# A change to a kernel

A Trainium2 kernel in raw Bass. Each change is traced through the code before it is run; then its result is given, and at the end why.

## The inputs

From the reference program:

~~~python
kernel_name = 'mk_conv_seq_d2_conv_nchw64_r2_2a6a9c'
~~~

The reference program's inputs, by name, type and shape:

~~~text
x: float32 [8, 32, 128, 128]
L0_conv_conv_w: float32 [72, 32]
L0_conv_bn_gamma: float32 [72]
L0_conv_bn_beta: float32 [72]
L0_conv_bn_mean: float32 [72]
L0_conv_bn_var: float32 [72]
L0_conv_lamb_l: float32 [32]
L0_conv_lamb_h: float32 [32]
L0_conv_inside_all: float32 [32, 1, 1]
L1_conv_w1: float32 [32, 32, 20, 20]
~~~

## The kernel

This version passes the check below. Parts that the changes do not touch are left out, as marked.

~~~python
from contextlib import ExitStack
import numpy as np
import concourse.bass as bass
from concourse import mybir
N, C, H = 8, 32, 128
MODES = 20
GROUPS, TAPS = 8, 9
J, Q, S = 4, 3, 2
SQ = S * Q
NP = SQ * 2 * J + 2 * J
NU = 2 * MODES + 4
NEDGE = 2 * (S * MODES + 1)
NDATA = SQ * NU + 2 * NEDGE
KT = TAPS + 1
KROWS = KT * J
PLANE = SQ * MODES
ND, NA, NB = 2 * PLANE, 3 * SQ * 8, 4 * PLANE
NTERM = 9
HALF = 33
NW = 2 * HALF
NF = 21 * 2
TRIPLES = 11
# ... lines 23 to 29 stand in the diff
O_BT = O_BAS + 3 * PLANE
O_TW = O_BT + N * N
O_LH = O_TW + NW
NC128 = O_LH + 3 * H
O_TAB = 0
O_MA = ND + NA + NB
O_MB, O_MC = O_MA + H, O_MA + 2 * H
O_PICK = O_MA + 3 * H
NC40 = O_PICK + GROUPS * TAPS
P_L, P_H, P_IN = 0, C, 2 * C
P_GAMMA = 3 * C
P_BETA, P_MEAN, P_VAR = P_GAMMA + GROUPS, P_GAMMA + 2 * GROUPS, P_GAMMA + 3 * GROUPS
NPAR = P_GAMMA + 4 * GROUPS
def frequency(s, j, q):
    a = min(Q * j + q, MODES // 2)
# ... lines 45 to 47 left out
def gaussian():
    k = np.exp(-0.5 * np.arange(-REACH, REACH + 1, dtype=np.float32) ** 2)
    return (k / k.sum()).astype(np.float64)
def blur_matrix(n):
    k = gaussian()
    m = np.zeros((n, n))
    for o in range(n):
        for i in range(2 * REACH + 1):
            m[o, min(max(o + i - REACH, 0), n - 1)] += k[i]
    return m
def constants():
# ... lines 59 to 87 left out
    for j in range(J):
        for s in range(S):
            for q in range(Q):
                a = frequency(s, j, q)
                ea = np.exp(1j * th * a)
                for b in range(MODES):
# ... lines 94 to 105 left out
                    if a == 0 and bb == 0:
                        d[TAPS, j, 0, s, q, b] = 1
                for di in (-1, 0, 1):
                    for dj in (-1, 1):
                        t, r = (di + 1) * 3 + dj + 1, (0 if dj < 0 else 1)
                        parts = [(r, ea ** di), (2 + r, -1j * ea ** di)]
                        if di:
                            parts.append((4 + (0 if di < 0 else 2) + r, 1 if di < 0 else ea))
                        for k, z in parts:
                            m = ([z, -1j * z * np.conj(ea), -z * np.conj(ea)] if dj < 0
                                 else [-1j * np.conj(ea) * z, z, 1j * z])
                            f[t, j, :, s, q, k] = np.real(m)
    table = np.concatenate([d.reshape(KROWS, ND), f.reshape(KROWS, NA), e.reshape(KROWS, NB)], 1)
    kept = np.concatenate([np.arange(HALF), np.arange(H - HALF, H)])
    tw = np.zeros((2, 2, BPAD, H))
    for b in range(MODES):
# ... lines 122 to 128 stand in the diff
        for a in range(MODES + 1):
            lh[s, s * NF + 2 * a] = rows @ np.cos(th * h * a)
            lh[s, s * NF + 2 * a + 1] = rows @ np.sin(th * h * a)
    wide = np.zeros((128, NC128), np.float32)
    pair = np.zeros((2, H // 2, 2, 2, NP))
    for i in range(2):
        pair[i, :, :, i] = lt.reshape(H // 2, 2, NP)
    wide[:, O_LT:O_RU] = pair.reshape(H, 4 * NP)
    wide[:, O_RU:O_RE] = ru.reshape(H, -1)
    wide[:, O_RE:O_BAS] = re
    wide[:, O_BAS:O_BT] = basis.reshape(1, -1)
    wide[:, O_BT:O_TW] = blur_matrix(N).T.reshape(1, -1)
    wide[:, O_TW:O_LH] = tw
    wide[:, O_LH:] = lh.transpose(1, 0, 2).reshape(128, -1)
# ... lines 143 to 150 left out
def hartley_conv_kernel(nc, x, wide, narrow, params, conv_wt, mix_w, out):
# ... lines 152 to 154 left out
    AX = mybir.AxisListType
    HC = C // 2
    G1 = 8
    NG1 = C // G1
    def view(ap, *dims):
        return bass.AP(tensor=ap.tensor, offset=ap.offset, ap=[ap.ap[0], *[list(d) for d in dims]])
    def from_(n, least):
        return not isinstance(n, int) or n >= least
    ctx = ExitStack()
    with ctx:
        def sb(name, shape):
            return ctx.enter_context(nc.sbuf_tensor(name, shape, fp32))
# ... lines 167 to 181 stand in the diff
        gain = sb("gain", [KROWS, 3, C])
        pick = sb("pick", [KROWS, GROUPS, TAPS])
        kb_mul = sb("kb_mul", [KROWS, 128])
        kb_add = sb("kb_add", [KROWS, 128])
        kb_tmp = sb("kb_tmp", [KROWS, 128])
        kb = sb("kb", [KROWS, 128])
        lf_all = sb("lf_all", [KROWS, GROUPS * TAPS])
        lf = sb("lf", [KROWS, GROUPS])
        lf_bn = sb("lf_bn", [KROWS, GROUPS])
        lf_tanh = sb("lf_tanh", [KROWS, GROUPS])
# ... lines 192 to 203 stand in the diff
        ps = ctx.enter_context(nc.psum_tensor("ps", [128, 8, 512], fp32))
# ... lines 205 to 276 stand in the diff
                    pe.wait_ge(coef_used, m)
# ... lines 278 to 299 stand in the diff
                pe.wait_ge(pool_done, n + 1)
                if from_(n, 1):
                    pe.wait_ge(k_step, (n - 1) * K_LINKS + 1)
# ... lines 303 to 327 stand in the diff
                    for s in range(S):
                        last = nc.tensor.matmul(
                            view(ps[q * C:(q + 1) * C, b // 8, at:at + 1], (1, 2 * J * N)),
                            w_sb[:, (s * Q + q) * MODES + b, :],
                            mixin[:, q * MODES + b, :, 1 - s:3 - s, :], start=(s == 0), stop=(s == 1))
                if b % 8 == 7 or b == MODES - 1:
                    last.then_inc(mix_done, 1)
            def to_columns(n, u):
                pe.wait_ge(modes_act, n + 1)
                pe.wait_ge(modes_dve, n + 1)
                if from_(n, 1):
                    pe.wait_ge(cols_act, n)
                    pe.wait_ge(cols_dve, n)
                for t in range(TRIPLES):
                    last = nc.tensor.matmul(ps[0:3 * NF, B_T + t // 6, (t % 6) * NW:(t % 6 + 1) * NW],
                                            modes[:, u, 3 * t:3 * t + 3, :], const(O_TW, (1, NW)),
                                            start=True, stop=True)
                    if t in (5, TRIPLES - 1):
                        last.then_inc(t_done, 1)
            def to_rows(n, u):
                pe.wait_ge(cols_act, n + 1)
                pe.wait_ge(cols_dve, n + 1)
                for k, (s, t, nt) in enumerate(CHUNKS):
                    if k >= 3:
                        pe.wait_ge(rows_dve if k % 2 == 0 else rows_act, n * 3 + (k - 3) // 2 + 1)
                    elif from_(n, 1):
                        pe.wait_ge(rows_dve if k % 2 == 0 else rows_act, (n - 1) * 3 + (k + 3) // 2 + 1)
# ... lines 355 to 360 stand in the diff
                to_rows(n - 1, (n - 1) % 2)
            with pe.Fori(1, 3) as it:
                for u in (1, 0):
                    n = it * 2 + (2 - u)
                    to_columns(n, u)
                    to_rows(n - 1, 1 - u)
            to_columns(N - 1, 1)
# ... lines 368 to 377 stand in the diff
                cs, v = quad // 2, quad % 2
                part = slice(32 * quad, 32 * quad + 32)
                for q in range(Q):
                    rows_q = slice(q * C, q * C + C)
                    for s in range(S):
                        js = [j for j in range(J) if (Q * j + q <= MODES // 2 if s == 0
                                                      else 0 < Q * j + q < MODES // 2)]
                        c = Q * js[0] + q
                        at = 2 * ((c if s == 0 else MODES - c) + v) + cs
                        step = 2 * Q if s == 0 else -2 * Q
                        last = copy(view(modes[part, u, 0, at:at + 1], (step, len(js)), (NF, C)),
                                    slot_view(n, rows_q, s * J + js[0], len(js)))
            last.then_inc(sem_done, 1)
        def place_rows(copy, k, u):
            s, t, nt = CHUNKS[k]
            return copy(view(rows[:, u, 3 * t + s, 0:1], (3 * H, nt), (H - HALF, 2), (1, HALF)),
                        view(ps[:, B_F[k % 3], 0:1], (NW, nt), (HALF, 2), (1, HALF)))
        def unmix(copy, bank):
            b0, nb = bank * 8, min(8, MODES - bank * 8)
            copy(view(mixed[:, 0, 0, b0:b0 + 1], (BPAD, J), (S * J * BPAD, N), (1, nb)),
                 view(ps[0:Q * C, bank, 0:1], (2 * N, J), (1, N), (2 * J * N, nb)))
            skip = 0
            if bank == 0:
                skip = 1
                copy(view(mixed[:, 0, J, 0:1], (BPAD, J), (S * J * BPAD, N)),
                     view(ps[0:Q * C, 0, N:N + 1], (2 * N, J), (1, N)))
# ... lines 404 to 443 stand in the diff
            unmix(nc.scalar.copy, 2).then_inc(mixed_act, 1)
            def modes_step(n, u):
                if from_(n, 2):
                    act.wait_ge(t_done, n * 2 - 2)
                place_modes(nc.scalar.copy, (0, 1), n, u, modes_act)
# ... lines 449 to 481 stand in the diff
            nc.vector.tensor_scalar(bn[:, 1, :], par_g[3], 1e-5, None, ALU.add).then_inc(setup, 1)
            nc.vector.scalar_tensor_tensor(gain[:, 0, :], par[:, P_IN:P_IN + C], 1.0, par[:, P_L:P_L + C],
                                           op0=ALU.add, op1=ALU.mult)
            tt(gain[:, 1, :], par[:, P_IN:P_IN + C], par[:, P_L:P_L + C], ALU.mult)
            nc.vector.tensor_scalar(gain[:, 2, :], par[:, P_H:P_H + C], 1.0, None, ALU.add).then_inc(setup, 1)
            dve.wait_ge(root_done, 1)
            nc.vector.reciprocal(lf[:, :], bn[:, 0, :]).then_inc(setup, 1)
            dve.wait_ge(setup, 3)
            def gains(i):
                return view(gain[:, i, 0:1], (0, J), (1, C))
            tt(bn[:, 0, :], par_g[0], lf[:, :], ALU.mult).then_inc(setup, 1)
            tt(view(kb_mul[:, 0:1], (C, J), (1, C)), gains(0),
               view(k_narrow[:, O_MA:O_MA + 1], (C, J), (1, C)), ALU.mult)
            tt(view(kb_add[:, 0:1], (C, J), (1, C)), gains(1),
               view(k_narrow[:, O_MC:O_MC + 1], (C, J), (1, C)), ALU.mult)
            tt(view(kb_tmp[:, 0:1], (C, J), (1, C)), gains(2),
               view(k_narrow[:, O_MB:O_MB + 1], (C, J), (1, C)), ALU.mult).then_inc(setup, 1)
# ... lines 499 to 502 left out
            tt(lf_bn[:, :], par_g[2], bn[:, 0, :], ALU.mult).then_inc(setup, 1)
            dve.wait_ge(setup, 6)
            tt(bn[:, 1, :], par_g[1], lf_bn[:, :], ALU.subtract).then_inc(setup, 1)
            dve.wait_ge(setup, 7)
            def taps(n):
                base = n * K_LINKS
                dve.wait_ge(lf_done, n + 1)
                tt(lf_all[:, :], ps[0:KROWS, B_LF, 0:GROUPS * TAPS],
                   view(pick[:, 0, 0:1], (1, GROUPS * TAPS)), ALU.mult).then_inc(k_step, 1)
                dve.wait_ge(k_step, base + 1)
                tr(lf[:, :], view(lf_all[:, 0:1], (TAPS, GROUPS), (1, TAPS)), AX.X, ALU.add).then_inc(k_step, 1)
                dve.wait_ge(k_step, base + 2)
                tt(lf_bn[:, :], lf[:, :], bn[:, 1, :], ALU.add).then_inc(bn_done, 1)
                dve.wait_ge(tanh_done, n + 1)
                tt(view(kb_tmp[:, 0:1], (C, J), (J, GROUPS), (1, C // GROUPS)),
                   view(lf_tanh[:, 0:1], (0, J), (1, GROUPS), (0, C // GROUPS)),
                   view(kb_mul[:, 0:1], (C, J), (J, GROUPS), (1, C // GROUPS)), ALU.mult).then_inc(k_step, 1)
                dve.wait_ge(k_step, base + 3)
                tt(kb[:, :], kb_tmp[:, :], kb_add[:, :], ALU.add).then_inc(kb_done, 1)
            def combine(m, u):
                base = m * F_LINKS
                entry = lambda at, *dims: view(data[:, u, at:at + 1], *dims)
                low = lambda at, *dims: view(ps[:, B_COEF, at:at + 1], *dims)
                edge = SQ * NU
                dve.wait_ge(coef_done, m + 1)
                dve.wait_ge(data_out, m + 1)
                tt(view(prod_a[:, 0, 0:1], (8 * SQ, 3), (8, SQ), (1, 4)), entry(2 * MODES, (0, 3), (NU, SQ), (1, 4)),
                   low(ND, (8 * SQ, 3), (8, SQ), (1, 4)), ALU.mult)
                tt(view(prod_a[:, 0, 4:5], (8, 3 * SQ), (1, 4)),
                   entry(edge + NEDGE // 2 - 1, (0, 3 * SQ), (NEDGE // 2, 4)),
                   low(ND + 4, (8, 3 * SQ), (1, 4)), ALU.mult).then_inc(f_step, 1)
                tt(view(terms[:, 0, 0:1], (MODES, SQ), (PLANE, 2), (1, MODES)),
                   entry(0, (NU, SQ), (MODES, 2), (1, MODES)),
                   low(0, (MODES, SQ), (PLANE, 2), (1, MODES)), ALU.mult)
                for s in range(S):
                    at = s * Q * MODES
                    last = tt(view(terms[:, 2, at:at + 1], (PLANE, 4), (MODES, Q), (1, MODES)),
                              entry(edge + s * MODES, (NEDGE // 2, 4), (0, Q), (1, MODES)),
                              view(ps[:, B_COEF + 1, at:at + 1], (PLANE, 4), (MODES, Q), (1, MODES)), ALU.mult)
                last.then_inc(coef_used, 1)
                dve.wait_ge(f_step, base + 1)
                tr(coef_a[:, :], prod_a[:, :, :], AX.X, ALU.add).then_inc(f_step, 1)
                dve.wait_ge(f_step, base + 2)
# ... lines 546 to 593 stand in the diff
                place_modes(nc.vector.tensor_copy, (2, 3), n, u, modes_dve)
            def cols_step(n, u):
# ... lines 596 to 624 stand in the diff
            nc.gpsimd.memset(mixin[:, :, :, :, :], 0.0)
            nc.gpsimd.memset(mixed[:, :, :, :], 0.0).then_inc(zeroed, 1)
            nc.gpsimd.memset(modes[:, :, :, :], 0.0)
# ... lines 628 to 640 stand in the diff
                pool.wait_ge(acc_done, n)
# ... lines 642 to 667 stand in the diff
    wide, narrow = constants()
    w1 = np.asarray(inputs["L1_conv_w1"])
    a_at = np.array([[[frequency(s, j, q) for q in range(Q)] for s in range(S)] for j in range(J)])
    b_at = np.array([[column(s, b) for b in range(MODES)] for s in range(S)])
    mix_w = w1[:, :, a_at[:, :, :, None], b_at[None, :, None, :]]
    mix_w = mix_w.transpose(2, 0, 3, 4, 5, 1).reshape(J * C, S * Q * MODES, C)
    edges = [0] * REACH + list(range(C)) + [C - 1] * REACH
    mix_w = np.ascontiguousarray(mix_w[:, :, edges])
    def per_channel(a):
        return np.broadcast_to(np.asarray(a).reshape(1, C), (KROWS, C))
    def per_tap(a):
        a = np.asarray(a).reshape(GROUPS, TAPS).T
# ... lines 680 to 698 left out
~~~

## The check

Each version is built for the chip and then run in the instruction-level simulator with its race detector on. The run must end, and the outputs must be finite and agree with the reference within bounds. A version can fail by a data race, a semaphore race, a deadlock, NaN or inf, wrong values, a read of memory that it has not written, or a refusal by the build. The simulator fills memory that was never written with NaN and refuses most reads of bytes that still belong to an earlier tile.

## Change 1, to the kernel above

~~~diff
--- before.py
+++ after.py
@@ -23,7 +23,8 @@
 BPAD = 32
 REACH = 4
 CPAD = C + 2 * REACH
-WSTEP = S * Q * MODES // N
+WSHARES = N - 2
+WSTEP = S * Q * MODES // WSHARES
 O_LT, O_RU = 0, 4 * NP
 O_RE = O_RU + S * 2 * NU
 O_BAS = O_RE + NEDGE
@@ -122,7 +123,7 @@
         tw[0, 0, b], tw[0, 1, b] = np.cos(th * h * b), -np.sin(th * h * (b + 1))
         tw[1, 0, b], tw[1, 1, b] = -np.sin(th * h * b), -np.cos(th * h * (b + 1))
     rows = blur_matrix(H)
-    tw = (tw.reshape(128, H) @ rows.T)[:, kept] * (0.5 / (H * H))
+    tw = (tw.reshape(128, H) @ rows.T)[:, kept] * (0.5 / (H * H) * gaussian()[-1])
     tw[:, HALF] = 0
     lh = np.zeros((3, 128, H))
     for s in range(3):
@@ -167,15 +168,16 @@
         def sem(name):
             return ctx.enter_context(nc.semaphore(name))
         x_ring = sb("x_ring", [H, 2, C // 2, 2 * H])
+        mixed_t = x_ring[:, 0]
         k_wide = sb("k_wide", [128, NC128])
         k_narrow = sb("k_narrow", [KROWS, NC40])
         par = sb("par", [KROWS, NPAR])
         conv_sb = sb("conv_sb", [C, GROUPS * TAPS])
         w_raw = sb("w_raw", [128, S * Q * MODES, CPAD])
         w_acc = sb("w_acc", [128, WSTEP * C])
-        w_pair = sb("w_pair", [128, 2, REACH, WSTEP, C])
+        w_pair = sb("w_pair", [128, REACH, WSTEP, C])
         w_sb = sb("w_sb", [128, S * Q * MODES, C])
-        y_sb = sb("y_sb", [H, NP, C])
+        y_sb = sb("y_sb", [H, 2, NP, C])
         data = sb("data", [128, 2, NDATA])
         pooled = sb("pooled", [C, 1])
         bn = sb("bn", [KROWS, 2, GROUPS])
@@ -192,12 +194,13 @@
         prod_a = sb("prod_a", [128, 3 * SQ, 8])
         coef_a = sb("coef_a", [128, 3 * SQ])
         terms = sb("terms", [128, NTERM, PLANE])
-        xht = sb("xht", [128, 2, PLANE])
+        xht = sb("xht", [128, PLANE])
+        parts = sb("parts", [128, 2, 2, Q * MODES])
         spread = sb("spread", [128, N, PLANE])
         acc = sb("acc", [128, N, PLANE])
+        idle = sb("idle", [128, 512])
         mixin = sb("mixin", [128, Q * MODES, J, 3, N])
         mixed = sb("mixed", [Q * C, N, S * J, BPAD])
-        mixed_t = sb("mixed_t", [Q * C, N, S * J, C])
         modes = sb("modes", [128, 2, C + 1, NF])
         cols = sb("cols", [3 * NF, 2, TRIPLES, NW])
         rows = sb("rows", [H, 2, C, H])
@@ -205,72 +208,88 @@
         consts_in, params_in, narrow_in, rest_in, weights_in = map(
             sem, ("consts_in", "params_in", "narrow_in", "rest_in", "weights_in"))
         x_in = [sem(f"x_in{i}") for i in range(4)]
-        s1_done, y_out, s2_done, pool_done, data_out = map(
-            sem, ("s1_done", "y_out", "s2_done", "pool_done", "data_out"))
+        x_first, idle_ready = sem("x_first"), sem("idle_ready")
+        s1_done, y_out, s2_first, s2_done, pool_done, data_out = map(
+            sem, ("s1_done", "y_out", "s2_first", "s2_done", "pool_done", "data_out"))
         setup, root_done, lf_done, k_step, bn_done, tanh_done, kb_done = map(
             sem, ("setup", "root_done", "lf_done", "k_step", "bn_done", "tanh_done", "kb_done"))
-        coef_done, coef_used, f_step, xht_done, spread_done, acc_done = map(
-            sem, ("coef_done", "coef_used", "f_step", "xht_done", "spread_done", "acc_done"))
-        pairs_done, blur_step, w_done, odd_done = map(sem, ("pairs_done", "blur_step", "w_done", "odd_done"))
-        zeroed, eo_dve, eo_pool, eo_act, mix_done, mixed_act, mixed_dve = map(
-            sem, ("zeroed", "eo_dve", "eo_pool", "eo_act", "mix_done", "mixed_act", "mixed_dve"))
+        coef_done, coef_used, f_step, parts_done, spread_done, acc_done, last_share = map(
+            sem, ("coef_done", "coef_used", "f_step", "parts_done", "spread_done", "acc_done", "last_share"))
+        pairs_done, blur_step = map(sem, ("pairs_done", "blur_step"))
+        zeroed, mixin_dve, mixin_act, mix_done, mixed_act, mixed_dve = map(
+            sem, ("zeroed", "mixin_dve", "mixin_act", "mix_done", "mixed_act", "mixed_dve"))
         turned, modes_act, modes_dve, t_done, cols_act, cols_dve = map(
             sem, ("turned", "modes_act", "modes_dve", "t_done", "cols_act", "cols_dve"))
         f_done, rows_act, rows_dve = map(sem, ("f_done", "rows_act", "rows_dve"))
         out_done = [sem(f"out_done{i}") for i in range(2)]
         B_DATA, B_LF, B_COEF = 4, 5, 6
         B_T, B_F = 3, (5, 6, 7)
-        K_LINKS, F_LINKS = 3, 3
+        K_LINKS, F_LINKS = 3, 5
         wide_row = k_wide[:, 0:1]
         def const(offset, *dims, rows_=128):
             return view(k_wide[0:rows_, offset:offset + 1], *dims)
         block = ctx.enter_context(nc.Block())
-        CHUNKS = [(s, t, (6 if t == 0 else (5 if s < 2 else 4))) for s in range(3) for t in (0, 6)]
+        CHUNKS = [(s, t, (6 if t == 0 else (5 if s < 2 else 4))) for t in (0, 6) for s in range(3)]
+        FIRST = 18
+        def data_at(sq):
+            if sq == 0:
+                return ps[:, B_LF, GROUPS * TAPS:GROUPS * TAPS + NU]
+            return ps[:, B_DATA, sq * NU:(sq + 1) * NU]
         @block.sync
         def _(sp):
             pairs = x.rearrange("n (k s) (p r) w -> n (s p) k (r w)", s=2, r=2)
-            def load(n, u):
-                for half in range(2):
-                    if from_(n, 2):
-                        sp.wait_ge(s1_done, (n - 2) * NG1 + (half + 1) * NG1 // 2)
-                    sp.dma_start(x_ring[:, u, half * HC // 2:(half + 1) * HC // 2, :],
-                                 pairs[n, :, half * HC // 2:(half + 1) * HC // 2, :]
-                                 ).then_inc(x_in[2 * u + half], 16)
+            def load(n, u, half):
+                if from_(n, 2):
+                    sp.wait_ge(s1_done, (n - 2) * NG1 + (half + 1) * NG1 // 2)
+                sp.dma_start(x_ring[:, u, half * HC // 2:(half + 1) * HC // 2, :],
+                             pairs[n, :, half * HC // 2:(half + 1) * HC // 2, :]).then_inc(x_in[2 * u + half], 16)
             sp.dma_start(k_wide[:, 0:O_BAS], wide[:, 0:O_BAS]).then_inc(consts_in, 16)
-            load(0, 0)
+            sp.dma_start(x_ring[:, 0, 0:HC // 4, :], pairs[0, :, 0:HC // 4, :]).then_inc(x_first, 16)
+            sp.dma_start(x_ring[:, 0, HC // 4:HC // 2, :], pairs[0, :, HC // 4:HC // 2, :]).then_inc(x_in[0], 16)
+            load(0, 0, 1)
+            load(1, 1, 0)
             sp.dma_start(par[:, :], params).then_inc(params_in, 16)
             sp.dma_start(conv_sb[:, :], conv_wt).then_inc(params_in, 16)
             sp.dma_start(k_narrow[:, :], narrow).then_inc(narrow_in, 16)
+            load(1, 1, 1)
             sp.dma_start(k_wide[:, O_BAS:], wide[:, O_BAS:]).then_inc(rest_in, 16)
-            load(1, 1)
+            load(2, 0, 0)
             sp.dma_start(w_raw[:, :, :], mix_w).then_inc(weights_in, 16)
-            for n in range(2, N):
-                load(n, n % 2)
+            load(2, 0, 1)
+            for n in range(3, N):
+                for half in range(2):
+                    load(n, n % 2, half)
             def store(n, u):
-                sp.wait_ge(rows_act, n * 3 + 3)
-                sp.wait_ge(rows_dve, n * 3 + 3)
-                dst = out[bass.ds(n, 1), :, :, :] if not isinstance(n, int) else out[n:n + 1, :, :, :]
-                sp.dma_start(dst.rearrange("a c h w -> h (a c) w"), rows[:, u, :, :]).then_inc(out_done[u], 16)
+                for lo, hi, act_steps, dve_steps in ((0, FIRST, 2, 1), (FIRST, C, 3, 3)):
+                    sp.wait_ge(rows_act, n * 3 + act_steps)
+                    sp.wait_ge(rows_dve, n * 3 + dve_steps)
+                    dst = out[bass.ds(n, 1), lo:hi, :, :]
+                    sp.dma_start(dst.rearrange("a c h w -> h (a c) w"), rows[:, u, lo:hi, :]
+                                 ).then_inc(out_done[u], 16)
             with sp.Fori(0, N // 2) as it:
                 for u in range(2):
                     store(it * 2 + u, u)
             for u in range(2):
-                sp.wait_ge(out_done[u], 16 * (N // 2))
+                sp.wait_ge(out_done[u], 32 * (N // 2))
         @block.tensor
         def _(pe):
-            def stage1(n, it, u, groups):
-                for g in groups:
-                    if g % 2 == 0:
-                        pe.wait_ge(x_in[2 * u + g // 2], it * 16 + 16)
-                    if from_(n, 1):
-                        pe.wait_ge(y_out, (n - 1) * NG1 + g + 1)
-                    for i in range(G1 // 2):
-                        for r in range(2):
-                            last = nc.tensor.matmul(ps[:, g, 2 * i * NP:2 * (i + 1) * NP],
-                                                    x_ring[:, u, g * G1 // 2 + i, r * H:(r + 1) * H],
-                                                    const(O_LT + r * 2 * NP, (1, 2 * NP)),
-                                                    start=(r == 0), stop=(r == 1))
-                    last.then_inc(s1_done, 1)
+            def keep_busy(count):
+                for _ in range(count):
+                    nc.tensor.matmul(ps[:, 0, :], idle[:, 0:128], idle[:, :], start=True, stop=True)
+            def stage1(n, it, u, g):
+                if isinstance(n, int) and n == 0 and g == 0:
+                    pe.wait_ge(x_first, 16)
+                elif g % 2 == 0 or (isinstance(n, int) and n == 0):
+                    pe.wait_ge(x_in[2 * u + g // 2], it * 16 + 16)
+                if from_(n, 1):
+                    pe.wait_ge(y_out, (n - 1) * NG1 + g + 1)
+                for i in range(G1 // 2):
+                    for r in range(2):
+                        last = nc.tensor.matmul(ps[:, g, 2 * i * NP:2 * (i + 1) * NP],
+                                                x_ring[:, u, g * G1 // 2 + i, r * H:(r + 1) * H],
+                                                const(O_LT + r * 2 * NP, (1, 2 * NP)),
+                                                start=(r == 0), stop=(r == 1))
+                last.then_inc(s1_done, 1)
             def coefficients(m):
                 pe.wait_ge(kb_done, m + 1)
                 if from_(m, 1):
@@ -278,22 +297,27 @@
                 nc.tensor.matmul(ps[:, B_COEF, 0:ND + NA], kb[:, :], k_narrow[:, 0:ND + NA], start=True, stop=True)
                 nc.tensor.matmul(ps[:, B_COEF + 1, 0:NB], kb[:, :], k_narrow[:, ND + NA:O_MA],
                                  start=True, stop=True).then_inc(coef_done, 1)
-            def stage2(n):
-                pe.wait_ge(y_out, (n + 1) * NG1)
-                if from_(n, 1):
-                    pe.wait_ge(data_out, n)
-                for sq in range(SQ):
-                    for cs in range(2):
-                        nc.tensor.matmul(ps[:, B_DATA, sq * NU:(sq + 1) * NU],
-                                         y_sb[:, (sq * 2 + cs) * J:(sq * 2 + cs + 1) * J, :],
-                                         const(O_RU + ((sq // Q) * 2 + cs) * NU, (1, NU)),
-                                         start=(cs == 0), stop=(cs == 1))
-                for r in range(2):
-                    at = SQ * NU + r * NEDGE
-                    last = nc.tensor.matmul(ps[:, B_DATA, at:at + NEDGE],
-                                            y_sb[:, NP - 2 * J + r * J:NP - J + r * J, :],
-                                            const(O_RE, (1, NEDGE)), start=True, stop=True)
-                last.then_inc(s2_done, 1)
+            def stage2(n, u, quarter):
+                if quarter == 0:
+                    pe.wait_ge(y_out, (n + 1) * NG1)
+                    if from_(n, 1):
+                        pe.wait_ge(data_out, n)
+                if quarter < 3:
+                    for sq in (2 * quarter, 2 * quarter + 1):
+                        for cs in range(2):
+                            last = nc.tensor.matmul(data_at(sq),
+                                                    y_sb[:, u, (sq * 2 + cs) * J:(sq * 2 + cs + 1) * J, :],
+                                                    const(O_RU + ((sq // Q) * 2 + cs) * NU, (1, NU)),
+                                                    start=(cs == 0), stop=(cs == 1))
+                        if sq == 0:
+                            last.then_inc(s2_first, 1)
+                else:
+                    for r in range(2):
+                        at = SQ * NU + r * NEDGE
+                        last = nc.tensor.matmul(ps[:, B_DATA, at:at + NEDGE],
+                                                y_sb[:, u, NP - 2 * J + r * J:NP - J + r * J, :],
+                                                const(O_RE, (1, NEDGE)), start=True, stop=True)
+                    last.then_inc(s2_done, 1)
             def filter_logits(n):
                 if not from_(n, 1):
                     pe.wait_ge(params_in, 32)
@@ -303,25 +327,37 @@
                 nc.tensor.matmul(ps[0:KROWS, B_LF, 0:GROUPS * TAPS], view(pooled[:, 0:1], (0, KROWS)),
                                  conv_sb[:, :], start=True, stop=True).then_inc(lf_done, 1)
             def load_step(n, it, u):
-                stage1(n, it, u, (0,))
-                if from_(n, 1):
-                    coefficients(n - 1)
-                stage1(n, it, u, range(1, NG1))
-                stage2(n)
-                filter_logits(n)
+                stage1(n, it, u, 0)
+                stage2(n - 1, 1 - u, 0)
+                stage1(n, it, u, 1)
+                filter_logits(n - 1)
+                stage2(n - 1, 1 - u, 1)
+                stage1(n, it, u, 2)
+                coefficients(n - 1)
+                stage2(n - 1, 1 - u, 2)
+                stage1(n, it, u, 3)
+                stage2(n - 1, 1 - u, 3)
+            pe.wait_ge(idle_ready, 1)
+            keep_busy(4)
             pe.wait_ge(consts_in, 16)
-            for u in range(2):
-                load_step(u, 0, u)
+            for g in range(NG1):
+                stage1(0, 0, 0, g)
+            load_step(1, 0, 1)
             with pe.Fori(1, N // 2) as it:
                 for u in range(2):
                     load_step(it * 2 + u, it, u)
+            stage2(N - 1, 1, 0)
+            filter_logits(N - 1)
+            for quarter in (1, 2, 3):
+                stage2(N - 1, 1, quarter)
             coefficients(N - 1)
-            pe.wait_ge(w_done, N)
+            keep_busy(6)
             pe.wait_ge(rest_in, 16)
-            pe.wait_ge(odd_done, J)
-            pe.wait_ge(eo_dve, J - 1)
-            pe.wait_ge(eo_pool, 1)
-            pe.wait_ge(eo_act, 1)
+            pe.wait_ge(parts_done, N)
+            keep_busy(8)
+            pe.wait_ge(blur_step, WSHARES * REACH)
+            pe.wait_ge(mixin_dve, 1)
+            pe.wait_ge(mixin_act, 1)
             for b in range(MODES):
                 for q in range(Q):
                     at = (b % 8) * 2 * J * N
@@ -355,6 +391,9 @@
                     nc.tensor.matmul(ps[:, B_F[k % 3], 0:nt * NW],
                                      const(O_LH + s * H, (1, H), rows_=3 * NF), cols[:, u, t:t + nt, :],
                                      start=True, stop=True).then_inc(f_done, 1)
+            pe.wait_ge(mixed_dve, 1)
+            pe.wait_ge(mixed_act, 1)
+            keep_busy(5)
             to_columns(0, 0)
             for n in (1, 2):
                 to_columns(n, n % 2)
@@ -368,10 +407,7 @@
             to_rows(N - 2, 0)
             to_rows(N - 1, 1)
         def slot_view(n, part, sj, count):
-            if isinstance(n, int):
-                at = mixed_t[part, n, sj, 0:1]
-            else:
-                at = mixed_t[part, bass.ds(n, 1), sj, 0:1]
+            at = mixed_t[part, bass.ds(n, 1), sj * C:sj * C + 1]
             return view(at, (C, count), (1, C))
         def place_modes(copy, quadrants, n, u, sem_done):
             for quad in quadrants:
@@ -404,40 +440,55 @@
             first, at = MODES - b0 - skip, N + skip * 2 * J * N
             return copy(view(mixed[:, 0, J, first:first + 1], (BPAD, J), (S * J * BPAD, N), (-1, nb - skip)),
                         view(ps[0:Q * C, bank, at:at + 1], (2 * N, J), (1, N), (2 * J * N, nb - skip)))
-        def negate_odd(j):
+        def place_parts(copy, j):
             part = slice(C * j, C * j + C)
-            o, neg = (view(mixin[part, 0, j, e, 0:1], (J * 3 * N, Q * MODES), (1, N)) for e in (0, 2))
-            return nc.scalar.mul(neg, o, -1.0)
-        def odd_even(tt, j, e):
+            return copy(view(mixin[part, 0, j, 0, 0:1], (N, 2), (J * 3 * N, Q * MODES), (1, N)),
+                        view(acc[part, 0, 0:1], (Q * MODES, 2), (1, Q * MODES), (PLANE, N)))
+        def place_minus_odd(j):
             part = slice(C * j, C * j + C)
-            half = Q * MODES
-            a = view(acc[part, 0, 0:1], (1, half), (PLANE, N))
-            b = view(acc[part, 0, half:half + 1], (1, half), (PLANE, N))
-            o = view(mixin[part, 0, j, e, 0:1], (J * 3 * N, half), (1, N))
-            return tt(o, a, b, ALU.add if e == 1 else ALU.subtract)
+            return nc.scalar.mul(view(mixin[part, 0, j, 2, 0:1], (J * 3 * N, Q * MODES), (1, N)),
+                                 view(acc[part, 0, 0:1], (1, Q * MODES), (PLANE, N)), -1.0)
         @block.scalar
         def _(act):
             act.wait_ge(setup, 1)
             nc.scalar.activation(bn[:, 0, :], bn[:, 1, :], ACT.Sqrt).then_inc(root_done, 1)
-            def load_step(n, it, u):
-                for g in range(NG1):
-                    act.wait_ge(s1_done, n * NG1 + g + 1)
-                    nc.scalar.copy(view(y_sb[:, 0, g * G1:g * G1 + 1], (1, G1), (C, NP)),
-                                   view(ps[:, g, 0:1], (NP, G1), (1, NP))).then_inc(y_out, 1)
-                act.wait_ge(s2_done, n + 1)
-                nc.scalar.mul(pooled[:, :], ps[0:C, B_DATA, 0:1], 1.0 / (H * H)).then_inc(pool_done, 1)
-                nc.scalar.copy(data[:, u, :], ps[:, B_DATA, 0:NDATA]).then_inc(data_out, 1)
-                act.wait_ge(bn_done, n + 1)
+            def empty(n, u, g):
+                act.wait_ge(s1_done, n * NG1 + g + 1)
+                nc.scalar.copy(view(y_sb[:, u, 0, g * G1:g * G1 + 1], (1, G1), (C, NP)),
+                               view(ps[:, g, 0:1], (NP, G1), (1, NP))).then_inc(y_out, 1)
+            def pool(m, u):
+                act.wait_ge(s2_first, m + 1)
+                nc.scalar.mul(pooled[:, :], ps[0:C, B_LF, GROUPS * TAPS:GROUPS * TAPS + 1], 1.0 / (H * H)
+                              ).then_inc(pool_done, 1)
+                nc.scalar.copy(data[:, u, 0:NU], data_at(0))
+            def tanh(m):
+                act.wait_ge(bn_done, m + 1)
                 nc.scalar.activation(lf_tanh[:, :], lf_bn[:, :], ACT.Tanh).then_inc(tanh_done, 1)
-            for u in range(2):
-                load_step(u, 0, u)
+            def keep_data(m, u):
+                act.wait_ge(s2_done, m + 1)
+                nc.scalar.copy(data[:, u, NU:], ps[:, B_DATA, NU:NDATA]).then_inc(data_out, 1)
+            def load_step(n, u):
+                empty(n, u, 0)
+                pool(n - 1, 1 - u)
+                empty(n, u, 1)
+                tanh(n - 1)
+                empty(n, u, 2)
+                empty(n, u, 3)
+                keep_data(n - 1, 1 - u)
+            for g in range(NG1):
+                empty(0, 0, g)
+            load_step(1, 1)
             with act.Fori(1, N // 2) as it:
                 for u in range(2):
-                    load_step(it * 2 + u, it, u)
+                    load_step(it * 2 + u, u)
+            pool(N - 1, 1)
+            tanh(N - 1)
+            keep_data(N - 1, 1)
+            act.wait_ge(last_share, 1)
+            act.wait_ge(zeroed, 2)
             for j in range(J):
-                act.wait_ge(odd_done, j + 1)
-                last = negate_odd(j)
-            last.then_inc(eo_act, 1)
+                place_minus_odd(j)
+            place_parts(nc.scalar.copy, J - 1).then_inc(mixin_act, 1)
             act.wait_ge(mix_done, 1)
             unmix(nc.scalar.copy, 0)
             act.wait_ge(mix_done, 3)
@@ -449,33 +500,34 @@
             def cols_step(n, u):
                 act.wait_ge(t_done, n * 2 + 1)
                 nc.scalar.copy(cols[:, u, 0:6, :], ps[0:3 * NF, B_T, 0:6 * NW]).then_inc(cols_act, 1)
-            def rows_step(n, u):
+            def rows_step(n, u, it):
+                if from_(it, 1):
+                    act.wait_ge(out_done[u], it * 32)
                 for k in (0, 2, 4):
                     act.wait_ge(f_done, n * 6 + k + 1)
-                    if k == 0 and from_(n, 2):
-                        act.wait_ge(out_done[u], ((n - u) // 2 if isinstance(n, int) else 0) * 16)
                     place_rows(nc.scalar.copy, k, u).then_inc(rows_act, 1)
             act.wait_ge(turned, 1)
             modes_step(0, 0)
             modes_step(1, 1)
             cols_step(0, 0)
+            act.wait_ge(turned, 2)
             for n in (1, 2):
                 modes_step(n + 1, (n + 1) % 2)
                 cols_step(n, n % 2)
-                rows_step(n - 1, (n - 1) % 2)
+                rows_step(n - 1, (n - 1) % 2, 0)
             with act.Fori(1, 3) as it:
                 for u in (1, 0):
                     n = it * 2 + (2 - u)
                     modes_step(n + 1, 1 - u)
                     cols_step(n, u)
-                    act.wait_ge(out_done[1 - u], it * 16)
-                    rows_step(n - 1, 1 - u)
+                    rows_step(n - 1, 1 - u, it)
             cols_step(N - 1, 1)
-            rows_step(N - 2, 0)
-            rows_step(N - 1, 1)
+            for n in (N - 2, N - 1):
+                rows_step(n, n % 2, n // 2)
         @block.vector
         def _(dve):
             tt, tr = nc.vector.tensor_tensor, nc.vector.tensor_reduce
+            nc.vector.memset(idle[:, :], 0.5).then_inc(idle_ready, 1)
             dve.wait_ge(params_in, 32)
             dve.wait_ge(narrow_in, 16)
             par_g = [par[:, o:o + GROUPS] for o in (P_GAMMA, P_BETA, P_MEAN, P_VAR)]
@@ -546,48 +598,64 @@
                 tt(view(terms[:, 6, 0:1], (MODES, 3 * SQ), (1, MODES)), view(coef_a[:, 0:1], (1, 3 * SQ), (0, MODES)),
                    const(O_BAS, (MODES, 3 * SQ), (1, MODES)), ALU.mult).then_inc(f_step, 1)
                 dve.wait_ge(f_step, base + 3)
+                tr(xht[:, :], view(terms[:, 0, 0:1], (1, PLANE), (PLANE, NTERM)), AX.X, ALU.add).then_inc(f_step, 1)
+                dve.wait_ge(f_step, base + 4)
                 if from_(m, 2):
                     dve.wait_ge(acc_done, m - 1)
-                tr(xht[:, u, :], view(terms[:, 0, 0:1], (1, PLANE), (PLANE, NTERM)), AX.X, ALU.add).then_inc(xht_done, 1)
+                half = Q * MODES
+                tt(parts[:, u, 0, :], xht[:, 0:half], xht[:, half:], ALU.subtract).then_inc(f_step, 1)
+                tt(parts[:, u, 1, :], xht[:, 0:half], xht[:, half:], ALU.add).then_inc(parts_done, 1)
             weight = [float(w) for w in gaussian()[REACH:]]
-            def blur_weights(n, u):
-                lo = w_raw[:, n * WSTEP, REACH:REACH + 1] if isinstance(n, int) else \
-                    w_raw[:, bass.ds(n * WSTEP, 1), REACH:REACH + 1]
-                to = w_sb[:, n * WSTEP, 0:1] if isinstance(n, int) else w_sb[:, bass.ds(n * WSTEP, 1), 0:1]
-                to = view(to, (1, WSTEP * C))
-                dve.wait_ge(pairs_done, (n + 1) * REACH)
-                nc.vector.tensor_scalar(w_acc[:, :], view(lo, (CPAD, WSTEP), (1, C)), weight[0], None,
-                                        ALU.mult).then_inc(blur_step, 1)
+            def blur_weights(share):
+                lo = w_raw[:, bass.ds(share * WSTEP, 1), REACH:REACH + 1]
+                to = view(w_sb[:, bass.ds(share * WSTEP, 1), 0:1], (1, WSTEP * C))
                 for k in range(1, REACH + 1):
-                    dve.wait_ge(blur_step, n * REACH + k)
-                    last = nc.vector.scalar_tensor_tensor(
-                        to if k == REACH else w_acc[:, :], view(w_pair[:, u, k - 1, 0, 0:1], (1, WSTEP * C)),
-                        weight[k], w_acc[:, :], op0=ALU.mult, op1=ALU.add)
-                    last.then_inc(w_done if k == REACH else blur_step, 1)
-            def load_step(n, it, u):
-                if from_(n, 1):
-                    combine(n - 1, 1 - u)
-                taps(n)
-                blur_weights(n, u)
+                    dve.wait_ge(pairs_done, share * REACH + k)
+                    if k > 1:
+                        dve.wait_ge(blur_step, share * REACH + (k - 1))
+                    nc.vector.scalar_tensor_tensor(
+                        to if k == REACH else w_acc[:, :],
+                        view(lo, (CPAD, WSTEP), (1, C)) if k == 1 else w_acc[:, :],
+                        weight[k - 1] / weight[k],
+                        view(w_pair[:, k - 1, 0, 0:1], (1, WSTEP * C)),
+                        op0=ALU.mult, op1=ALU.add).then_inc(blur_step, 1)
+            def load_step(m, u):
+                combine(m, u)
+                taps(m + 1)
+                blur_weights(m)
             dve.wait_ge(rest_in, 16)
-            for u in range(2):
-                load_step(u, 0, u)
-            with dve.Fori(1, N // 2) as it:
+            taps(0)
+            dve.wait_ge(weights_in, 16)
+            for m in range(2):
+                load_step(m, m)
+            with dve.Fori(1, N // 2 - 1) as it:
                 for u in range(2):
-                    load_step(it * 2 + u, it, u)
-            combine(N - 1, 1)
-            dve.wait_ge(acc_done, N)
+                    load_step(it * 2 + u, u)
+            taps(N - 1)
+            for m in (N - 2, N - 1):
+                combine(m, m % 2)
+            dve.wait_ge(acc_done, N - 1)
+            dve.wait_ge(parts_done, N)
+            dve.wait_ge(f_step, N * F_LINKS)
+            share = blur_matrix(N)[:, N - 1]
+            for k in np.flatnonzero(share):
+                last = nc.vector.scalar_tensor_tensor(
+                    acc[:, int(k), :], view(parts[:, 1, 0, 0:1], (1, PLANE)), float(share[k]), acc[:, int(k), :],
+                    op0=ALU.mult, op1=ALU.add)
+            last.then_inc(last_share, 1)
+            dve.wait_ge(last_share, 1)
             dve.wait_ge(zeroed, 2)
-            for j in range(J):
-                odd_even(tt, j, 0).then_inc(odd_done, 1)
             for j in range(J - 1):
-                odd_even(tt, j, 1).then_inc(eo_dve, 1)
+                last = place_parts(nc.vector.tensor_copy, j)
+            last.then_inc(mixin_dve, 1)
             dve.wait_ge(mix_done, 2)
             unmix(nc.vector.tensor_copy, 1).then_inc(mixed_dve, 1)
             dve.wait_ge(mixed_dve, 1)
             dve.wait_ge(mixed_act, 1)
-            nc.vector.transpose(view(mixed_t[:, 0, 0, 0:1], (1, N * S * J * C)),
-                                view(mixed[:, 0, 0, 0:1], (1, N * S * J * C))).then_inc(turned, 1)
+            def turn(lo, hi):
+                size = (hi - lo) * S * J * C
+                nc.vector.transpose(view(mixed_t[0:Q * C, lo, 0:1], (1, size)),
+                                    view(mixed[:, lo, 0, 0:1], (1, size))).then_inc(turned, 1)
             def modes_step(n, u):
                 if from_(n, 2):
                     dve.wait_ge(t_done, n * 2 - 2)
@@ -596,29 +664,32 @@
                 dve.wait_ge(t_done, n * 2 + 2)
                 nc.vector.tensor_copy(cols[:, u, 6:TRIPLES, :],
                                       ps[0:3 * NF, B_T + 1, 0:(TRIPLES - 6) * NW]).then_inc(cols_dve, 1)
-            def rows_step(n, u):
+            def rows_step(n, u, it):
+                if from_(it, 1):
+                    dve.wait_ge(out_done[u], it * 32)
                 for k in (1, 3, 5):
                     dve.wait_ge(f_done, n * 6 + k + 1)
                     place_rows(nc.vector.tensor_copy, k, u).then_inc(rows_dve, 1)
+            turn(0, 2)
             dve.wait_ge(turned, 1)
             modes_step(0, 0)
             modes_step(1, 1)
             cols_step(0, 0)
+            turn(2, N)
+            dve.wait_ge(turned, 2)
             for n in (1, 2):
                 modes_step(n + 1, (n + 1) % 2)
                 cols_step(n, n % 2)
-                rows_step(n - 1, (n - 1) % 2)
+                rows_step(n - 1, (n - 1) % 2, 0)
             with dve.Fori(1, 3) as it:
                 for u in (1, 0):
                     n = it * 2 + (2 - u)
                     modes_step(n + 1, 1 - u)
                     cols_step(n, u)
-                    dve.wait_ge(out_done[1 - u], it * 16)
-                    rows_step(n - 1, 1 - u)
+                    rows_step(n - 1, 1 - u, it)
             cols_step(N - 1, 1)
             for n in (N - 2, N - 1):
-                dve.wait_ge(out_done[n % 2], (n // 2) * 16)
-                rows_step(n, n % 2)
+                rows_step(n, n % 2, n // 2)
         @block.gpsimd
         def _(pool):
             tt = nc.gpsimd.tensor_tensor
@@ -628,13 +699,11 @@
             nc.gpsimd.memset(rows[:, :, :, :], 0.0).then_inc(zeroed, 1)
             pool.wait_ge(rest_in, 16)
             def spread_step(n, u):
-                pool.wait_ge(xht_done, n + 1)
-                src = view(xht[:, u, 0:1], (0, N), (1, PLANE))
-                if isinstance(n, int):
-                    at = k_wide[:, O_BT + n * N:O_BT + n * N + 1]
-                else:
-                    at = k_wide[:, bass.ds(n * N + O_BT, 1)]
-                weight = view(at, (1, N), (0, PLANE))
+                pool.wait_ge(parts_done, n + 1)
+                pool.wait_ge(f_step, (n + 1) * F_LINKS)
+                src = view(parts[:, u, 0, 0:1], (0, N), (1, PLANE))
+                weight = view(k_wide[:, bass.ds(n * N + O_BT, 1)] if not isinstance(n, int) else
+                              const(O_BT + n * N, (1, 1)), (1, N), (0, PLANE))
                 if not from_(n, 1):
                     tt(acc[:, :, :], src, weight, ALU.mult).then_inc(acc_done, 1)
                     return
@@ -642,26 +711,24 @@
                 tt(spread[:, :, :], src, weight, ALU.mult).then_inc(spread_done, 1)
                 pool.wait_ge(spread_done, n)
                 tt(acc[:, :, :], acc[:, :, :], spread[:, :, :], ALU.add).then_inc(acc_done, 1)
-            def pair_step(n, u):
-                if from_(n, 2):
-                    pool.wait_ge(w_done, n - 1)
-                for k in range(1, REACH + 1):
-                    lo, hi = (w_raw[:, n * WSTEP, REACH + d:REACH + d + 1] if isinstance(n, int) else
-                              w_raw[:, bass.ds(n * WSTEP, 1), REACH + d:REACH + d + 1] for d in (-k, k))
-                    tt(w_pair[:, u, k - 1, :, :], view(lo, (CPAD, WSTEP), (1, C)),
-                       view(hi, (CPAD, WSTEP), (1, C)), ALU.add).then_inc(pairs_done, 1)
-            def load_step(n, u):
-                pair_step(n, u)
-                spread_step(n, u)
+            def pair_step(share, distances):
+                for k in distances:
+                    if from_(share, 1):
+                        pool.wait_ge(blur_step, (share - 1) * REACH + k)
+                    lo, hi = (view(w_raw[:, bass.ds(share * WSTEP, 1), REACH + d:REACH + d + 1], (CPAD, WSTEP), (1, C))
+                              for d in (-k, k))
+                    tt(w_pair[:, k - 1, :, :], lo, hi, ALU.add).then_inc(pairs_done, 1)
+            def load_step(m, u):
+                pair_step(m, (1, 2))
+                spread_step(m, u)
+                pair_step(m, (3, 4))
             pool.wait_ge(weights_in, 16)
             for u in range(2):
                 load_step(u, u)
-            with pool.Fori(1, N // 2) as it:
+            with pool.Fori(1, N // 2 - 1) as it:
                 for u in range(2):
                     load_step(it * 2 + u, u)
-            pool.wait_ge(acc_done, N)
-            pool.wait_ge(zeroed, 2)
-            odd_even(tt, J - 1, 1).then_inc(eo_pool, 1)
+            spread_step(N - 2, 0)
 def kernel(**inputs):
     import concourse.bacc as bacc
     from concourse.bass_utils import run_bass_kernel_spmd
~~~

### Trace

1. Hunks in diff order.
- Constants: `WSHARES = 6`, `WSTEP = 120 // 6 = 20` (was 15). `tw` is scaled by `gaussian()[-1]`.
- Buffers: `mixed_t` aliases `x_ring[:, 0]`; `w_pair` is single; `y_sb` is doubled; `xht` is single; `parts` and `idle` are new.
- Semaphores: `x_first`, `idle_ready`, `s2_first`, `parts_done`, `last_share`, `mixin_*`. `F_LINKS = 5`. `CHUNKS` is reordered; `data_at(0)` sits in bank 5.
- SP: loads reordered and split, stores split at channel 18.
- PE: `keep_busy` on bank 0, stage 2 in quarters, filter one image behind.
- ACT: `empty`, `pool`, `tanh`, `keep_data`; later `place_minus_odd`, `place_parts`.
- DVE: `idle`, `parts`, Horner blur, `last_share`, split `turn`.
- Pool: `spread_step` from `parts`, `pair_step` in two halves, the last image left to DVE.

2. Space, bytes per partition:
- x_ring 32768, k_wide 5424, k_narrow 5280, par 512, conv_sb 288, w_raw 19200, w_acc 2560, w_pair 10240, w_sb 15360, y_sb 14336, data 3424: 109392.
- pooled to lf_tanh 3172, prod_a 576, coef_a 72, terms 4320, xht 480, parts 960, spread and acc 7680, idle 2048: 128700.
- mixin 23040, mixed 8192, modes 11088, cols 5808, rows 32768: 209596.
The Trainium skill's SBUF page gives about 208 KiB usable. The sum fits by about 3,200, and the old layout came to 212572.

3. Loads. Group 0 of image 0 reads pairs 0..3, covered by `x_first`; group 1 reads 4..7 after `x_in[0] >= 16`. Can image 2's increment of `x_in[0]` meet that wait? `load(2,0,0)` waits `s1_done >= 2`, which follows group 1. Closed. Image 6 waits 3*16+16 = 64, the fourth increment. `load(2,0,0)` ahead of the weights needs only constants and image 0, both issued already, and the DVE's memset of `idle`, which waits for nothing, so SP does not block in a cycle.

4. `y_sb`. ACT writes slot u for image n after `s1_done` of n. PE queued stage 2 of n-2 in `load_step(n-1)`, before stage 1 of n, and matmuls complete in program order. Closed. Stage 1 of n waits `y_out` of n-1 group by group.

5. Stage 2. Quarter 0 writes sq 0 to bank 5, columns 72:116, and sq 1 to bank 4, columns 44:88. Does a start flag break an accumulation? Each cs pair is adjacent in issue, and nothing accumulates across pairs. Columns 44:428 of bank 4 are all written before `keep_data` reads them. `data` slot reuse: `pool(m)` follows `coefficients(m-1)`, which waited for combine m-2's `coef_used`. Closed.

6. Bank 5, inside one image. ACT does:
`nc.scalar.mul(pooled..., ps[0:C, B_LF, 72:73]).then_inc(pool_done, 1)`
`nc.scalar.copy(data[:, u, 0:NU], data_at(0))`
The copy reads bank 5 on 128 partitions and comes after the increment. PE does `pe.wait_ge(pool_done, n + 1)` and then writes `ps[0:KROWS, B_LF, 0:72]`, bank 5, partitions 0..39. What holds the matmul until the copy ends? The other wait, `k_step >= (n-1)*3+1`, concerns the previous image. `data_out`, which would cover the copy, is awaited by PE only in the next stage 2. Nothing orders them.

7. Does time keep them apart? In the loop, stage 1 of group 1 stands between quarter 0 and `filter_logits`, so the ACT copy may be over by then. In the tail the lines are `stage2(N - 1, 1, 0)` then `filter_logits(N - 1)` directly. PE has only sq 1's two matmuls left, then stands at `pool_done >= 8`. ACT's mul raises it and the copy starts at the same moment as the matmul. Columns are disjoint, but the bank and quadrants 0 and 1 are shared. The Trainium skill's PSUM page says that a TensorE write and a ScalarE read in one bank and quadrant collide even at disjoint columns, and asks for guards by bank. Taps also reads bank 5 on DVE after `lf_done`, equally unordered with that copy.

8. Next image's bank 5 write: quarter 0 waits `data_out`, raised after `tanh`, after `bn_done`, after taps read bank 5. Closed in that direction.

9. Combine: `f_step` reaches base+1 products, +2 reduction, +3 basis, +4 `xht`, +5 difference, then `parts_done`. Images 0, 3 and 7 have bases 0, 15, 35; the total 40 equals `N * F_LINKS`. Slot reuse for m = 7 waits `acc_done >= 6`, so spread 5 is done. Pool spreads 0..5 plus 6 give 7, the DVE's `N - 1`. DVE adds column 7 of the blur, matching the transposed table. Closed.

10. Blur: shares 0..5 in both engines, `blur_step` total 24. Share 2, k = 3: Pool waits 1*4+3 = 7, DVE waits `pairs_done >= 11` and `blur_step >= 10`. The ratios give the sum divided by weight[4], which `tw` restores. The result is linear up to there. Whether the builder minds a [20, 32] input beside a flat 640 one is not shown for this instruction; element counts agree.

11. Tail deadlock? taps(7) needs filter 7, which needs pool(7); coefficients(7) needs combine(6)'s `coef_used`, and combine(6) needs coefficients(6), already queued. No cycle.

12. `keep_busy`: `idle` is written before `idle_ready`. Bank 0's last read before the six is covered by `y_out >= 32`; before the five by `mixed_act`, which follows ACT's bank 0 reads. Closed.

13. Alias `mixed_t`: one image takes 256 floats, one pair row. The last x reader is stage 1 of image 6, ahead of the mixing that `turn` waits on. `turned` 1 covers images 0 and 1, 2 the rest; both engines wait. `mixin` parts 0, 1, 2 hold odd, even and minus odd, placed after `last_share` and `zeroed`.

14. Stores: chunks 0..2 fill channels 0..17 (ACT 2, DVE 1), the rest 18..31. Image 6 writes slot 0 after `out_done[0] >= 96`, three images of 32. Closed.

15. Weighing: the arithmetic, counts and space hold. The one open place is bank 5, where `pool_done` is raised one instruction too early for the copy, with direct overlap expected for image 7. The forecast is a PSUM bank conflict; the remaining doubt is whether the check judges disjoint columns by bank.

Verdict before the run: it fails with a data race (chance of passing: 42 in 100).

### Result

The version failed with a data race.

~~~text
PsumBankConflict: PSUM bank conflict (core 0): PE WRITE(ps) and the earlier Activation READ(ps) both use PSUM bank 5, partitions 0-31, and nothing orders them: the earlier instruction is Activation instruction #8 and engine PE is only synchronized with Activation instructions through #7.
Prior Instruction I-809 : ACT TensorCopy out=[dt.float32@data_set:[[856, 128], [1, 44]]] in=[dt.float32@ps_set+2632:[[4096, 128], [1, 44]]] 
Current Instruction I-214 :  PE Matmult wait:S[pool_done]>=1 out=[dt.float32@ps_set+2560:[[4096, 40], [1, 72]]] in=[dt.float32@conv_sb_set:[[72, 32], [1, 72]], dt.float32@pooled_set:[[1, 32], [0, 40]]] start_tensor_calc=True stop_tensor_calc=True tile_size=(32, 64) tile_position=(0, 0)  update:S[lf_done]++1
~~~

## Trying a fix

Step 6 found this fault. PE's `filter_logits` matmul (I-214, columns 0:72 of bank 5) waits `pool_done` >= 1, which reaches Activation #7, the `mul`; I-809, the `copy` of `data_at(0)`, is #8. One repair is to raise `pool_done` after both reads; exchanging the two lines does.

~~~diff
--- before.py
+++ after.py
@@ -459,7 +459,7 @@
             def pool(m, u):
                 act.wait_ge(s2_first, m + 1)
+                nc.scalar.copy(data[:, u, 0:NU], data_at(0))
                 nc.scalar.mul(pooled[:, :], ps[0:C, B_LF, GROUPS * TAPS:GROUPS * TAPS + 1], 1.0 / (H * H)
                               ).then_inc(pool_done, 1)
-                nc.scalar.copy(data[:, u, 0:NU], data_at(0))
             def tanh(m):
                 act.wait_ge(bn_done, m + 1)
~~~

`pool_done` now follows both ACT reads of bank 5, so the matmul and the taps read behind `lf_done` follow them too. The copy needs only `s2_first`, and its `data` slot was freed by the `coef_used` wait before it, so no cycle or count changes. The first conflict stopped the run early; the mixed input shapes in `blur_weights`, the `mixed_t` alias and the final numbers remain untested. Passing is the likelier end. Chance of passing: 80 in 100.

The patched version passed the check.

The run confirms the exchange: the conflict is gone, and the outputs agree with the reference; the patched version was not run on a chip. It cures the fault by adding only the missing order. It gives up the overlap of the 44-column copy with the logits matmul. Raising `pool_done` on the copy in the old order would serve as well. The forecast calls the mixed input shapes in `blur_weights` untested, but the failing version had already been built with them; only their values were open.

## Why change 1 failed

The rule that decides is the one of the Trainium skill's PSUM page: guard by bank and quadrant, not by address. In the earlier kernel the mul and the copy both read bank 4 (`B_DATA`), while the logits went to bank 5, so `pool_done` could come between them. By that page, accesses that overlap in time raise `PSUM_COLLISION` and can corrupt the read, so a chip is exposed too.

The trace in hindsight. The trace's verdict was right. Step 6 decided it, with the right pair and the right missing order. The space sum (209596), the 40 `f_step` increments and the blur and store counts recount correctly and hold. Step 7 judged overlap in time and picked image 7; the checker needs only missing order and stopped at image 0, where the same lines stand. The result settles step 15's doubt: disjoint columns in one bank do conflict. The second pair, which step 7 names, the `taps` read of bank 5 against the copy, was not reported; the patched version orders it through `pool_done` and `lf_done`. Step 10 left open how the builder takes the blur's operand shapes; the failing version was built with them, and the patched version passes with them unchanged.

To carry over. When a change moves a result into a PSUM bank that another engine also uses, list the accesses of different engines that share the bank and a quadrant, and check that a wait orders each such pair, even if the columns are disjoint. A semaphore raised by one instruction does not cover a later instruction of the same engine.
